# A change to a kernel

A Trainium2 kernel in raw Bass. Each change is traced through the code before it is run; then its result is given, and at the end why.

## The inputs

From the reference program:

~~~python
kernel_name = 'mk_flamingo_gated_d1_seqx_r2_bcf1f4'
~~~

The reference program's inputs, by name, type and shape:

~~~text
x: float32 [2, 1024, 2048]
ctx_4096: float32 [2, 2048, 2048]
g_xattn: float32 [1]
g_ffn: float32 [1]
L0_xattn_x1_scale: float32 [1]
L0_xattn_x1_zp: float32 [1]
L0_xattn_x2_scale: float32 [1]
L0_xattn_x2_zp: float32 [1]
L0_ffn_base_W: float32 [2048, 2048]
L0_ffn_router_W: float32 [8, 2048]
L0_ffn_lora_A: float32 [8, 2048, 16]
L0_ffn_lora_B: float32 [8, 16, 2048]
~~~

## The kernel

This version passes the check below.

~~~python
import concourse.bass as bass
from concourse import mybir
from contextlib import ExitStack
F32 = mybir.dt.float32
F32R = mybir.dt.float32r
BF16 = mybir.dt.bfloat16
F16 = mybir.dt.float16
U8 = mybir.dt.uint8
ALU = mybir.AluOpType
ACT = mybir.ActivationFunctionType
AX = mybir.AxisListType
P = 128
D = 2048
TOK = 2048
K = D // P
NW = 512
NB = D // NW
GT = 512
G = TOK // GT
M = GT // P
TILES = G * M
ITS = G * NB
E, R = 8, 16
ER = E * R
AR = ER + E
TOP_K = 2
SCALING = 2.0
EPS = 1e-5
MID = 128.0
PK = 4
CP = K // PK
CS = 3
WK = 2
WP = K // WK
WG = NB * WP
RING = 4
LEAD = 2 * RING
CHAIN_B = 54
KIB = 1024
UNIT_AT = {4 + 2 * u if u < M else 7 + u: u for u in range(M * ITS)}
TILE_AT = {2 * t if t < M else 16 * (t // M) - 5 + 3 * (t % M): t for t in range(TILES)}
PIECE_AT = dict(zip([0, 1, 2, 3, 5, 7, 8, 9] + list(range(11, 19)) + [27 + 3 * e // 2 for e in range(16)],
                    range(2 * NB * CP)))
SLOTS = max(UNIT_AT) + 3
B0 = 57
class Chain:
    def __init__(self, eng, sem, base=0):
        self.eng, self.sem, self.base, self.n = eng, sem, base, 0
    def __call__(self, ins, wait=True):
        self.n += 1
        ins.then_inc(self.sem, 1)
        if wait:
            self.eng.wait_ge(self.sem, self.base + self.n)
def build(nc, x, ctx, wt, ar, lb, scal, x1s, out):
    es = ExitStack()
    with es:
        top = nc.sbuf_base
        def at(name, off, shape, dt):
            return nc.alloc_sbuf_tensor_at(name, shape, dt, offset=off)
        def psum(name, shape, dt):
            return es.enter_context(nc.psum_tensor(name, shape, dt))
        def sem(name):
            return es.enter_context(nc.semaphore(name))
        XG0 = (top + 31) // 32 * 32
        XG1 = XG0 + 32 * KIB
        AT0 = XG1 + 32 * KIB
        AT1 = AT0 + 16 * KIB
        CTX = AT1 + 16 * KIB
        CST = CTX + 64 * KIB
        SMALL = CST + 28 * KIB
        LAST = SMALL + 22 * KIB
        xg = [at("x_group_even", XG0, [P, M, D], F32), at("x_group_odd", XG1, [P, M, D], F32)]
        aT = [at("aT_even", AT0, [P, K, GT], BF16), at("aT_odd", AT1, [P, K, GT], BF16)]
        ctxq = at("ctx_quant", CTX, [P, NB, K, NW], BF16)
        cst = [at(f"ctx_stage{s}", CST + 8 * KIB * s, [P, PK, NW], F32) for s in range(CS)]
        cu8 = [at(f"ctx_u8_{s}", CST + 24 * KIB + 2 * KIB * s, [P, PK, NW], U8) for s in range(2)]
        anat = at("a_rows", SMALL, [P, D], BF16)
        xu8 = at("x_u8", SMALL + 4 * KIB, [P, D], U8)
        csum = at("ctx_part_sums", SMALL + 6 * KIB, [P, NB, NW], F16)
        tree = at("ctx_tree_sums", SMALL + 10 * KIB, [P, K // 2, NW], F16)
        colb = [at(f"col_term{s}", SMALL + 18 * KIB + 2 * KIB * s, [P, NW], F32) for s in range(2)]
        wst = [at(f"w_stage{s}", AT0 + 4 * KIB * s, [P, WK * NW], F32) for s in range(RING)]
        wh = [at(f"w_hi{s}", XG1 + 8 * KIB * s, [P, WK * NW], F32R) for s in range(RING)]
        wl = [at(f"w_lo{s}", XG1 + 8 * KIB * s + 4 * KIB, [P, WK * NW], F32R) for s in range(RING)]
        hh = at("hT_hi", CTX, [P, K, GT], F32R)
        hl = at("hT_lo", CTX + 32 * KIB, [P, K, GT], F32R)
        arw = at("ar_hi_lo", CST, [P, K, 2, AR], F32R)
        bh = at("b_hi", AT1, [P, D], F32R)
        bl = at("b_lo", AT1 + 8 * KIB, [P, D], F32R)
        res = [at(f"residual{m}", SMALL + 2 * KIB * m, [P, NW], F32) for m in range(M)]
        mids = at("mid_scaled", SMALL + 8 * KIB, [P, M, E, R], F32)
        mth = at("midT_hi", SMALL + 10 * KIB, [P, GT], F32R)
        mtl = at("midT_lo", SMALL + 12 * KIB, [P, GT], F32R)
        mid = at("mid", SMALL + 14 * KIB, [P, M, AR], F32)
        rank = at("router_rank", SMALL + 17 * KIB, [P, M, E, E], F32)
        rankeq = at("router_rank_eq", SMALL + 18 * KIB, [P, M, E, E], F32)
        o = [LAST]
        def keep(name, shape, dt, size):
            off, o[0] = o[0], o[0] + (size + 31) // 32 * 32
            return at(name, off, shape, dt)
        idf = keep("identity_f32", [P, P], F32, 512)
        idb = keep("identity_bf16", [P, P], BF16, 256)
        ones = keep("ones_f16", [P, P], F16, 256)
        tri = keep("earlier_expert", [P, E, E], F32, 256)
        sc = keep("scalars", [P, 6], F32, 24)
        th = keep("gates", [P, 2], F32, 8)
        cst_ = keep("constants", [P, 8], F32, 32)
        st = keep("bn_chunks", [P, 4 * 6], F32, 96)
        st2 = keep("bn_chunks_group", [P, M, 4 * 6], F32, 384)
        mv = keep("mean_var", [P, M, 2], F32, 32)
        ve = keep("var_eps", [P, M], F32, 16)
        sd = keep("std", [P, M], F32, 16)
        rs = keep("rstd", [P, M], F32, 16)
        nt = keep("newton", [P, M], F32, 16)
        qs = keep("quant_scale_bias", [P, 4], F32, 16)
        asum = keep("a_row_sum", [P, 1], F32, 4)
        crow = keep("row_terms", [P, TILES], F32, 64)
        lg = keep("logits_minus_max", [P, M, E], F32, 128)
        ex = keep("exp_logits", [P, M, E], F32, 128)
        rk = keep("rank", [P, M, E], F32, 128)
        wsel = keep("expert_weights", [P, M, E], F32, 128)
        mx = keep("logit_max", [P, M], F32, 16)
        den = keep("weight_sum", [P, M], F32, 16)
        assert o[0] <= nc.sbuf_usable_end, (o[0], nc.sbuf_usable_end)
        s1, z1, s2, z2 = (sc[:, i:i + 1] for i in range(4))
        inv1, inv2, cg, d1, d2, cd1, cd2, ckd = (cst_[:, i:i + 1] for i in range(8))
        gate2 = th[:, 1:2]
        acc = [psum(f"acc{m}", [P, NW], F32) for m in range(M)]
        tpa = psum("aT_psum", [P, K, P], BF16)
        tpb = [tpa[:, 8 * s:8 * s + 8, :].rearrange("p a b -> p (a b)").bitcast(F32) for s in range(2)]
        colp = psum("col_psum", [P, NW], F32)
        acc0b = psum("acc0_odd", [P, NW], F32)
        def bank(j, m):
            return acc0b if m == 0 and j % 2 else acc[m]
        s_const = sem("s_const")
        s_gate = sem("s_gate")
        s_cst = sem("s_cst")
        s_id = sem("s_id")
        s_chain = sem("s_chain")
        x_in = [[sem(f"x_in{a}{m}") for m in range(M)] for a in range(2)]
        var_ready = sem("var_ready")
        std_ready = sem("std_ready")
        qs_ready = sem("qs_ready")
        xu8_ready = sem("xu8_ready")
        a_ready = sem("a_ready")
        tp_ready = sem("tp_ready")
        aT_ready = sem("aT_ready")
        xr_ready = sem("xr_ready")
        c_in = [sem(f"c_in{s}") for s in range(CS)]
        cu8_ready = sem("cu8_ready")
        c_conv = sem("c_conv")
        block_ready = sem("block_ready")
        col_ready = sem("col_ready")
        colb_ready = sem("colb_ready")
        pool_add = sem("pool_add")
        pe_unit = sem("pe_unit")
        x1_ready = sem("x1_ready")
        x1_stored = [sem(f"x1_stored{a}") for a in range(2)]
        s_chain_b = sem("s_chain_b")
        g_in = [sem(f"g_in{m}") for m in range(M)]
        xn_ready = sem("xn_ready")
        var2_ready = sem("var2_ready")
        std2_ready = sem("std2_ready")
        w_in = [sem(f"w_in{s}") for s in range(RING)]
        wh_ready = sem("wh_ready")
        wl_ready = sem("wl_ready")
        w_used = sem("w_used")
        t_ready = sem("t_ready")
        hh_ready = sem("hh_ready")
        hl_ready = sem("hl_ready")
        ar_done = sem("ar_done")
        ar_evac = sem("ar_evac")
        lg_ready = sem("lg_ready")
        ex_ready = sem("ex_ready")
        mids_ready = sem("mids_ready")
        mt_ready = sem("mt_ready")
        mth_ready = sem("mth_ready")
        mtl_ready = sem("mtl_ready")
        acc_done = sem("acc_done")
        r_in = [sem(f"r_in{m}") for m in range(M)]
        out_ready = sem("out_ready")
        out_stored = [sem(f"out_stored{m}") for m in range(M)]
        def rows(t, g, m, n):
            return t[bass.ds(g * GT + m * P, P), n * NW:(n + 1) * NW]
        def w_piece(X):
            Y = X % WG
            k0, n = WK * (Y % WP), Y // WP
            return wt[k0 * P:(k0 + WK) * P, n * NW:(n + 1) * NW].rearrange("(k p) n -> p k n", p=P)
        def lead_piece(i):
            return 4 * AR if i < RING else NW
        block = es.enter_context(nc.Block())
        @block.sync
        def _(sp):
            def load_x(t):
                g, m = t // M, t % M
                if g >= 2:
                    sp.wait_ge(x1_stored[g % 2], 16 * NB * (g // 2))
                sp.dma_start(xg[g % 2][:, m, :], x[t * P:(t + 1) * P, :]).then_inc(x_in[g % 2][m], 16)
            def load_ctx(q):
                c, p = q // CP, q % CP
                b, n = c // NB, c % NB
                if q >= CS:
                    sp.wait_ge(cu8_ready, q - CS + 1)
                src = ctx[b, p * PK * P:(p + 1) * PK * P, n * NW:(n + 1) * NW]
                sp.dma_start(cst[q % CS][:, :, :], src.rearrange("(k p) n -> p k n", p=P))\
                    .then_inc(c_in[q % CS], 16)
            def load_group(g):
                for m in range(M):
                    sp.dma_start(xg[0][:, m, :], x1s[bass.ds(g * GT + m * P, P), :])\
                        .then_inc(g_in[m], 16)
            def load_lead(i, slot):
                w = lead_piece(i)
                if i < RING:
                    src = ar[4 * i * P:4 * (i + 1) * P, :].rearrange("(k p) n -> p k n", p=P)
                    dst = wst[slot][:, 0:w].rearrange("p (k n) -> p k n", n=AR)
                else:
                    src, dst = lb[:, (i - RING) * NW:(i - RING + 1) * NW], wst[slot][:, 0:w]
                sp.dma_start(dst, src).then_inc(w_in[slot], 16)
            def load_w(X):
                sp.dma_start(wst[X % RING][:, :].rearrange("p (k n) -> p k n", n=NW), w_piece(X))\
                    .then_inc(w_in[X % RING], 16)
            def load_res(g, n):
                for m in range(M):
                    sp.dma_start(res[m][:, :], rows(x1s, g, m, n)).then_inc(r_in[m], 16)
            sp.dma_start(sc[:, :], scal).then_inc(s_const, 16)
            load_x(0)
            load_ctx(0)
            for s in range(1, SLOTS):
                if s in PIECE_AT:
                    load_ctx(PIECE_AT[s])
                if s in TILE_AT:
                    load_x(TILE_AT[s])
                if s == B0:
                    sp.wait_ge(x1_stored[0], 16 * NB * 2)
                    load_group(0)
                    sp.wait_ge(pe_unit, M * NB * (G - 1))
                    for r in range(RING):
                        load_lead(r, r)
            for a in range(2):
                sp.wait_ge(x1_stored[a], 16 * NB * 2)
            for X in range(RING):
                sp.wait_ge(wl_ready, X + 1)
                load_w(X)
            load_res(0, 0)
            for r in range(RING):
                sp.wait_ge(wl_ready, RING + r + 1)
                load_lead(RING + r, r)
            def group(g, last):
                for j in range(NB):
                    for q in range(WP):
                        X = WP * j + RING + q
                        if not (last and X >= WG):
                            sp.wait_ge(wl_ready, g * WG + (LEAD + X - RING + 1))
                            load_w(X)
                        if j == 0 and q == 0 and not last:
                            sp.wait_ge(t_ready, g * K + K)
                            load_group(g + 1)
                    if not (last and j == NB - 1):
                        for m in range(M):
                            sp.wait_ge(out_stored[m], g * (16 * NB) + 16 * (j + 1))
                        if j < NB - 1:
                            load_res(g, j + 1)
                        else:
                            load_res(g + 1, 0)
            with sp.Fori(0, G - 1) as g:
                group(g, False)
            group(G - 1, True)
            for m in range(M):
                sp.wait_ge(out_stored[m], 16 * ITS)
        @block.gpsimd
        def _(pool):
            pool.memset(idf[:, :], 0.0).then_inc(s_id, 1)
            pool.memset(idb[:, :], 0.0).then_inc(s_id, 1)
            pool.memset(ones[:, :], 1.0).then_inc(s_id, 1)
            pool.memset(tri[:, :, :], 1.0).then_inc(s_id, 1)
            pool.wait_ge(s_id, 4)
            for t in (idf, idb):
                pool.affine_select(out=t[:, :], in_=t[:, :], compare_op=ALU.not_equal, fill=1.0, base=0,
                                   pattern=[[-1, P]], channel_multiplier=1).then_inc(s_id, 1)
            pool.affine_select(out=tri[:, :, :], in_=tri[:, :, :], compare_op=ALU.is_gt, fill=0.0, base=0,
                               pattern=[[1, E], [-1, E]], channel_multiplier=0).then_inc(s_id, 1)
            def ctx_widen(q):
                c, p = q // CP, q % CP
                pool.wait_ge(cu8_ready, q + 1)
                if c >= NB:
                    pool.wait_ge(pe_unit, M * (c + 1))
                pool.tensor_scalar(ctxq[:, c % NB, PK * p:PK * (p + 1), :], cu8[q % 2][:, :, :], -MID, 1.0,
                                   ALU.add, ALU.mult).then_inc(c_conv, 1)
            def row_term(t):
                pool.wait_ge(a_ready, t + 1)
                tile = xg[(t // M) % 2][:, t % M, :]
                pool.tensor_scalar(tile, tile, crow[:, t:t + 1], 1.0, ALU.add, ALU.mult).then_inc(xr_ready, 1)
            def add_col_term(u):
                i, m = u // M, u % M
                g, n = i // NB, i % NB
                pool.wait_ge(colb_ready, i + 1)
                pool.wait_ge(xr_ready, M * g + m + 1)
                blk = xg[g % 2][:, m, n * NW:(n + 1) * NW]
                pool.tensor_tensor(blk, blk, colb[i % 2][:, :], ALU.add).then_inc(pool_add, 1)
            for s in range(SLOTS):
                if s in PIECE_AT:
                    ctx_widen(PIECE_AT[s])
                if s - 3 in TILE_AT:
                    row_term(TILE_AT[s - 3])
                if s - 1 in UNIT_AT:
                    add_col_term(UNIT_AT[s - 1])
        @block.scalar
        def _(act):
            act.wait_ge(s_const, 16)
            act.activation(th[:, :], sc[:, 4:6], ACT.Tanh).then_inc(s_gate, 1)
            def std(t):
                act.wait_ge(var_ready, t + 1)
                act.activation(sd[:, 0:1], ve[:, 0:1], ACT.Sqrt).then_inc(std_ready, 1)
            def x_to_u8(t):
                act.wait_ge(qs_ready, t + 1)
                if t >= 1:
                    act.wait_ge(a_ready, t)
                act.activation(xu8[:, :], xg[(t // M) % 2][:, t % M, :], ACT.Identity,
                               scale=qs[:, 0:1], bias=qs[:, 1:2]).then_inc(xu8_ready, 1)
            def ctx_to_u8(q):
                act.wait_ge(c_in[q % CS], 16 * (q // CS + 1))
                if q >= 2:
                    act.wait_ge(c_conv, q - 1)
                act.activation(cu8[q % 2][:, :, :], cst[q % CS][:, :, :], ACT.Identity,
                               scale=inv2, bias=z2).then_inc(cu8_ready, 1)
            def aT_copy(t):
                g, m = t // M, t % M
                act.wait_ge(tp_ready, t + 1)
                if g >= 2:
                    act.wait_ge(pe_unit, M * NB * (g - 1))
                act.activation(aT[g % 2][:, :, m * P:(m + 1) * P], tpa[:, :, :], ACT.Copy)\
                    .then_inc(aT_ready, 1)
            def store_x1(i):
                g, n = i // NB, i % NB
                act.wait_ge(x1_ready, M * (i + 1))
                dst = x1s[g * GT:(g + 1) * GT, n * NW:(n + 1) * NW].rearrange("(m p) n -> p m n", p=P)
                act.dma_start(dst, xg[g % 2][:, :, n * NW:(n + 1) * NW]).then_inc(x1_stored[g % 2], 16)
            act.wait_ge(s_cst, 1)
            for s in range(SLOTS):
                if s in PIECE_AT:
                    ctx_to_u8(PIECE_AT[s])
                if s - 1 in TILE_AT:
                    x_to_u8(TILE_AT[s - 1])
                if s - 3 in TILE_AT:
                    aT_copy(TILE_AT[s - 3])
                if s in TILE_AT:
                    std(TILE_AT[s])
                if UNIT_AT.get(s - 2, 0) % M == M - 1:
                    store_x1(UNIT_AT[s - 2] // M)
                if s == B0 + M:
                    act.wait_ge(var2_ready, 1)
                    act.activation(sd[:, :], ve[:, :], ACT.Sqrt).then_inc(std2_ready, 1)
                if s == B0 + M + 2:
                    for r in range(RING):
                        act.wait_ge(w_in[r], 16)
                        w = lead_piece(r)
                        act.activation(arw[:, 4 * r:4 * r + 4, 0, :],
                                       wst[r][:, 0:w].rearrange("p (k n) -> p k n", n=AR), ACT.Copy)\
                            .then_inc(wh_ready, 1)
            def w_hi(g, X, lead=LEAD):
                s = X % RING
                act.wait_ge(w_in[s], g * (16 * WG // RING) + 16 * ((lead + X) // RING + 1))
                if lead == LEAD:
                    act.wait_ge(w_used, g * WG + (X - RING + 1))
                act.activation(wh[s][:, :], wst[s][:, :], ACT.Copy).then_inc(wh_ready, 1)
            def b_hi(r):
                act.wait_ge(w_in[r], 16 * 3)
                act.activation(bh[:, r * NW:(r + 1) * NW], wst[r][:, 0:NW], ACT.Copy).then_inc(wh_ready, 1)
            def h_hi(g, k):
                act.wait_ge(t_ready, g * K + (k + 1))
                act.activation(hh[:, k, :], tpb[k % 2], ACT.Copy).then_inc(hh_ready, 1)
            for k in range(K):
                h_hi(0, k)
                if k % 2:
                    i = k // 2
                    if i == 0:
                        act.wait_ge(x1_stored[1], 16 * NB * 2)
                    if i < RING:
                        w_hi(0, i, lead=RING)
                    else:
                        b_hi(i - RING)
            def group(g, last):
                act.wait_ge(lg_ready, g + 1)
                act.activation(ex[:, :, :], lg[:, :, :], ACT.Exp).then_inc(ex_ready, 1)
                for j in range(NB):
                    for q in range(WP):
                        if j == 0 and q == 3:
                            act.wait_ge(mt_ready, g + 1)
                            act.activation(mth[:, :], colp[:, :], ACT.Copy).then_inc(mth_ready, 1)
                        if j == 1 and q == 4 and not last:
                            act.wait_ge(var2_ready, g + 2)
                            act.activation(sd[:, :], ve[:, :], ACT.Sqrt).then_inc(std2_ready, 1)
                        if j == NB - 1 and not last:
                            h_hi(g + 1, 2 * q)
                            h_hi(g + 1, 2 * q + 1)
                        X = WP * j + RING + q
                        if not (last and X >= WG):
                            w_hi(g, X)
                    for m in range(M):
                        act.wait_ge(out_ready, g * ITS + (M * j + m + 1))
                        act.dma_start(rows(out, g, m, j), res[m][:, :]).then_inc(out_stored[m], 16)
            with act.Fori(0, G - 1) as g:
                group(g, False)
            group(G - 1, True)
        @block.vector
        def _(dve):
            link = Chain(dve, s_chain)
            dve.wait_ge(s_const, 16)
            link(dve.reciprocal(inv1, s1))
            link(dve.reciprocal(inv2, s2))
            link(dve.tensor_scalar(d1, z1, -1.0, MID, ALU.mult, ALU.add))
            link(dve.tensor_scalar(d2, z2, -1.0, MID, ALU.mult, ALU.add))
            dve.wait_ge(s_gate, 1)
            link(dve.tensor_scalar(cg, th[:, 0:1], s1, s2, ALU.mult, ALU.mult))
            link(dve.tensor_scalar(cd1, cg, d1, None, ALU.mult))
            link(dve.tensor_scalar(cd2, cg, d2, None, ALU.mult))
            dve.tensor_scalar(ckd, cd1, d2, float(D), ALU.mult, ALU.mult).then_inc(s_cst, 1)
            dve.wait_ge(s_cst, 1)
            def chunk_stats(chain, chunks, src):
                for c in range(D // NW):
                    chain(dve.bn_stats(chunks[:, 6 * c:6 * c + 6], src[:, c * NW:(c + 1) * NW]), wait=c == D // NW - 1)
            def rstd(chain, w):
                chain(dve.reciprocal(rs[:, 0:w], sd[:, 0:w]))
                if w == 1:
                    chain(dve.scalar_tensor_tensor(out=nt[:, 0:1], in0=rs[:, 0:1], scalar=rs[:, 0:1],
                                                   in1=ve[:, 0:1], op0=ALU.mult, op1=ALU.mult))
                else:
                    chain(dve.tensor_tensor(nt[:, 0:w], rs[:, 0:w], rs[:, 0:w], ALU.mult))
                    chain(dve.tensor_tensor(nt[:, 0:w], nt[:, 0:w], ve[:, 0:w], ALU.mult))
                chain(dve.tensor_scalar(nt[:, 0:w], nt[:, 0:w], -0.5, 1.5, ALU.mult, ALU.add))
                chain(dve.tensor_tensor(rs[:, 0:w], rs[:, 0:w], nt[:, 0:w], ALU.mult))
            def x_stats(t):
                g, m = t // M, t % M
                dve.wait_ge(x_in[g % 2][m], 16 * (g // 2 + 1))
                chunk_stats(link, st[:, :], xg[g % 2][:, m, :])
                link(dve.bn_aggr(mv[:, 0, :], st[:, :]))
                dve.tensor_scalar(ve[:, 0:1], mv[:, 0, 1:2], EPS, None, ALU.add).then_inc(var_ready, 1)
            def x_scale(t):
                dve.wait_ge(std_ready, t + 1)
                rstd(link, 1)
                link(dve.tensor_scalar(qs[:, 0:1], rs[:, 0:1], inv1, None, ALU.mult))
                dve.scalar_tensor_tensor(out=qs[:, 1:2], in0=mv[:, 0, 0:1], scalar=qs[:, 0:1], in1=z1,
                                         op0=ALU.mult, op1=ALU.subtract, reverse1=True).then_inc(qs_ready, 1)
            def x_widen(t):
                dve.wait_ge(xu8_ready, t + 1)
                if t >= 1:
                    dve.wait_ge(tp_ready, t)
                link(dve.tensor_scalar(anat[:, :], xu8[:, :], -MID, 0.0, ALU.add, ALU.add,
                                       accum_out=asum[:, :]))
                dve.tensor_scalar(crow[:, t:t + 1], asum[:, :], cd2, ckd, ALU.mult, ALU.add)\
                    .then_inc(a_ready, 1)
            def ctx_sums(c):
                dve.wait_ge(c_conv, CP * (c + 1))
                src, w = ctxq[:, c % NB, :, :], K // 2
                while w:
                    dst = tree[:, 0:w, :] if w > 1 else csum[:, c % NB, :].unsqueeze(1)
                    ins = dve.tensor_tensor(dst, src[:, 0:w, :], src[:, w:2 * w, :], ALU.add)
                    if w > 1:
                        link(ins)
                    else:
                        ins.then_inc(block_ready, 1)
                    src, w = tree, w // 2
            def col_term(i):
                dve.wait_ge(col_ready, i + 1)
                if i >= 2:
                    dve.wait_ge(pool_add, M * (i - 1))
                dve.tensor_scalar(colb[i % 2][:, :], colp[:, :], cd1, None, ALU.mult)\
                    .then_inc(colb_ready, 1)
            def evac(u):
                i, m = u // M, u % M
                g, n = i // NB, i % NB
                dve.wait_ge(pe_unit, u + 1)
                dve.wait_ge(pool_add, u + 1)
                blk = xg[g % 2][:, m, n * NW:(n + 1) * NW]
                dve.scalar_tensor_tensor(out=blk, in0=acc[m][:, :], scalar=cg, in1=blk, op0=ALU.mult,
                                         op1=ALU.add).then_inc(x1_ready, 1)
            def group_stats(chain, g, m):
                dve.wait_ge(g_in[m], g * 16 + 16)
                chunk_stats(chain, st2[:, m, :], xg[0][:, m, :])
            def group_mean_var(chain, m):
                chain(dve.bn_aggr(mv[:, m, :], st2[:, m, :]))
            def group_var(chain):
                dve.tensor_scalar(ve[:, :], mv[:, :, 1], EPS, None, ALU.add).then_inc(var2_ready, 1)
            def normalise(chain, m):
                blk = xg[0][:, m, :]
                ins = dve.tensor_scalar(blk, blk, mv[:, m, 0:1], rs[:, m:m + 1], ALU.subtract, ALU.mult)
                if m == M - 1:
                    ins.then_inc(xn_ready, 1)
                else:
                    chain(ins)
            for s in range(SLOTS):
                if UNIT_AT.get(s - 1, 1) % M == 0:
                    col_term(UNIT_AT[s - 1] // M)
                if s - 2 in UNIT_AT:
                    evac(UNIT_AT[s - 2])
                if s - 1 in TILE_AT:
                    x_scale(TILE_AT[s - 1])
                if s - 2 in TILE_AT:
                    x_widen(TILE_AT[s - 2])
                if s in TILE_AT:
                    x_stats(TILE_AT[s])
                if PIECE_AT.get(s - 1, 0) % CP == CP - 1:
                    ctx_sums(PIECE_AT[s - 1] // CP)
                if B0 + 1 <= s <= B0 + M:
                    group_stats(link, 0, s - B0 - 1)
                    group_mean_var(link, s - B0 - 1)
                if s == B0 + M:
                    group_var(link)
                if s == B0 + M + 1:
                    dve.wait_ge(std2_ready, 1)
                    rstd(link, M)
                if B0 + M + 1 <= s <= B0 + 2 * M:
                    normalise(link, s - B0 - M - 1)
                if s == B0 + 2 * M + 1:
                    for r in range(RING):
                        dve.wait_ge(wh_ready, r + 1)
                        w = lead_piece(r)
                        dve.tensor_tensor(arw[:, 4 * r:4 * r + 4, 1, :],
                                          wst[r][:, 0:w].rearrange("p (k n) -> p k n", n=AR),
                                          arw[:, 4 * r:4 * r + 4, 0, :].bitcast(F32), ALU.subtract)\
                            .then_inc(wl_ready, 1)
            def w_lo(g, X, lead=LEAD):
                s = X % RING
                dve.wait_ge(wh_ready, g * WG + (lead + X + 1))
                dve.tensor_tensor(wl[s][:, :], wst[s][:, :], wh[s][:, :].bitcast(F32), ALU.subtract)\
                    .then_inc(wl_ready, 1)
            def b_lo(r):
                dve.wait_ge(wh_ready, LEAD + r + 1)
                cols = slice(r * NW, (r + 1) * NW)
                dve.tensor_tensor(bl[:, cols], wst[r][:, 0:NW], bh[:, cols].bitcast(F32), ALU.subtract)\
                    .then_inc(wl_ready, 1)
            def h_lo(g, k):
                dve.wait_ge(hh_ready, g * K + (k + 1))
                dve.tensor_tensor(hl[:, k, :], tpb[k % 2], hh[:, k, :].bitcast(F32), ALU.subtract)\
                    .then_inc(hl_ready, 1)
            for k in range(K):
                h_lo(0, k)
                if k % 2:
                    i = k // 2
                    if i < RING:
                        w_lo(0, i, lead=RING)
                    else:
                        b_lo(i - RING)
            def router(chain, g):
                for m in range(M):
                    dve.wait_ge(ar_done, g * M + (m + 1))
                    chain(dve.tensor_copy(mid[:, m, :], acc[m][:, 0:AR]), wait=m == M - 1)
                for m in range(M):
                    dve.tensor_tensor(mid[:, m, :], acc[m][:, AR:2 * AR], mid[:, m, :], ALU.add)\
                        .then_inc(ar_evac, 1)
                dve.wait_ge(ar_evac, g * M + M)
                L = mid[:, :, ER:AR]
                chain(dve.tensor_reduce(mx[:, :], L, AX.X, ALU.max))
                dve.tensor_tensor(lg[:, :, :], L, mx[:, :].unsqueeze(2).to_broadcast([P, M, E]),
                                  ALU.subtract).then_inc(lg_ready, 1)
                for m in range(M):
                    lj = mid[:, m, ER:AR].unsqueeze(1).to_broadcast([P, E, E])
                    le = mid[:, m, ER:AR].unsqueeze(2).to_broadcast([P, E, E])
                    chain(dve.tensor_tensor(rank[:, m, :, :], lj, le, ALU.is_gt))
                    chain(dve.tensor_tensor(rankeq[:, m, :, :], lj, le, ALU.is_equal))
                    chain(dve.tensor_tensor(rankeq[:, m, :, :], rankeq[:, m, :, :], tri[:, :, :], ALU.mult))
                chain(dve.tensor_tensor(rank[:, :, :, :], rank[:, :, :, :], rankeq[:, :, :, :], ALU.add))
                chain(dve.tensor_reduce(rk[:, :, :], rank[:, :, :, :], AX.X, ALU.add))
                dve.wait_ge(ex_ready, g + 1)
                chain(dve.scalar_tensor_tensor(out=wsel[:, :, :], in0=rk[:, :, :], scalar=float(TOP_K),
                                               in1=ex[:, :, :], op0=ALU.is_lt, op1=ALU.mult))
                chain(dve.tensor_reduce(den[:, :], wsel[:, :, :], AX.X, ALU.add))
                chain(dve.reciprocal(den[:, :], den[:, :]))
                chain(dve.scalar_tensor_tensor(out=wsel[:, :, :], in0=wsel[:, :, :], scalar=SCALING,
                                               in1=den[:, :].unsqueeze(2).to_broadcast([P, M, E]),
                                               op0=ALU.mult, op1=ALU.mult))
                for m in range(M):
                    ins = dve.tensor_tensor(mids[:, m, :, :],
                                            mid[:, m, 0:ER].rearrange("p (e r) -> p e r", r=R),
                                            wsel[:, m, :].unsqueeze(2).to_broadcast([P, E, R]), ALU.mult)
                    if m == M - 1:
                        ins.then_inc(mids_ready, 1)
                    else:
                        chain(ins)
            def group(g, last):
                chain = Chain(dve, s_chain_b, g * CHAIN_B)
                router(chain, g)
                for j in range(NB):
                    for q in range(WP):
                        if j == 0 and q == 3:
                            dve.wait_ge(mth_ready, g + 1)
                            dve.tensor_tensor(mtl[:, :], colp[:, :], mth[:, :].bitcast(F32), ALU.subtract)\
                                .then_inc(mtl_ready, 1)
                        if not last and j == 1:
                            if q < M:
                                group_stats(chain, g + 1, q)
                            if q == M + 1:
                                dve.wait_ge(std2_ready, g + 2)
                                rstd(chain, M)
                                for m in range(M):
                                    normalise(chain, m)
                        if j == NB - 1 and not last:
                            h_lo(g + 1, 2 * q)
                            h_lo(g + 1, 2 * q + 1)
                        X = WP * j + RING + q
                        if not (last and X >= WG):
                            w_lo(g, X)
                        if not last and j == 1 and q < M:
                            group_mean_var(chain, q)
                            if q == M - 1:
                                group_var(chain)
                    for m in range(M):
                        dve.wait_ge(acc_done, g * ITS + (M * j + m + 1))
                        dve.wait_ge(r_in[m], g * (16 * NB) + 16 * (j + 1))
                        dve.scalar_tensor_tensor(out=res[m][:, :], in0=bank(j, m)[:, :], scalar=gate2,
                                                 in1=res[m][:, :], op0=ALU.mult, op1=ALU.add)\
                            .then_inc(out_ready, 1)
                assert last or chain.n == CHAIN_B, chain.n
            with dve.Fori(0, G - 1) as g:
                group(g, False)
            group(G - 1, True)
        @block.tensor
        def _(pe):
            pe.wait_ge(s_id, 7)
            def transpose_a(t):
                pe.wait_ge(a_ready, t + 1)
                if t >= 1:
                    pe.wait_ge(aT_ready, t)
                for k in range(K):
                    ins = pe.transpose(tpa[:, k, :], anat[:, k * P:(k + 1) * P], idb[:, :])
                ins.then_inc(tp_ready, 1)
            def unit(u):
                i, m = u // M, u % M
                g, n = i // NB, i % NB
                c = NB * (g // 2) + n
                pe.wait_ge(c_conv, CP * (c + 1))
                pe.wait_ge(aT_ready, M * g + m + 1)
                if i >= 1:
                    pe.wait_ge(x1_ready, u - M + 1)
                for k in range(K):
                    ins = pe.matmul(acc[m][:, :], aT[g % 2][:, k, m * P:(m + 1) * P], ctxq[:, n, k, :],
                                    start=(k == 0), stop=(k == K - 1))
                ins.then_inc(pe_unit, 1)
                if m == 0:
                    pe.wait_ge(block_ready, c + 1)
                    if i >= 1:
                        pe.wait_ge(colb_ready, i)
                    pe.matmul(colp[:, :], ones[:, :], csum[:, n, :], start=True, stop=True)\
                        .then_inc(col_ready, 1)
            for s in range(SLOTS):
                if s in UNIT_AT:
                    unit(UNIT_AT[s])
                if s - 2 in TILE_AT:
                    transpose_a(TILE_AT[s - 2])
            def three(out_, lh, ll, rh, rl, first, final):
                pe.matmul(out_, lh, rh, start=first, stop=False)
                pe.matmul(out_, lh, rl, start=False, stop=False)
                return pe.matmul(out_, ll, rh, start=False, stop=final)
            def transpose_h(g, k):
                if k == 0:
                    pe.wait_ge(xn_ready, g + 1)
                if not (isinstance(g, int) and k < 2):
                    pe.wait_ge(hl_ready, g * K + (k - 1))
                for m in range(M):
                    ins = pe.transpose(tpb[k % 2][:, m * P:(m + 1) * P], xg[0][:, m, k * P:(k + 1) * P],
                                       idf[:, :])
                ins.then_inc(t_ready, 1)
            def tok(m):
                return slice(m * P, (m + 1) * P)
            def ar_slice(g, k):
                if k == 0:
                    pe.wait_ge(wl_ready, RING)
                pe.wait_ge(hl_ready, g * K + (k + 1))
                for m in range(M):
                    if k == 0:
                        if isinstance(g, int):
                            pe.wait_ge(x1_ready, M * (ITS - 1) + m + 1)
                        elif m > 0:
                            pe.wait_ge(out_ready, g * ITS + (m + 1 - M))
                    both = arw[:, k, :, :].rearrange("p s n -> p (s n)")
                    pe.matmul(acc[m][:, 0:2 * AR], hh[:, k, tok(m)], both, start=(k == 0), stop=False)
                    ins = pe.matmul(acc[m][:, 0:2 * AR], hl[:, k, tok(m)], both, start=False,
                                    stop=(k == K - 1))
                    if k == K - 1:
                        ins.then_inc(ar_done, 1)
            transpose_h(0, 0)
            transpose_h(0, 1)
            for k in range(K):
                ar_slice(0, k)
                if k + 2 < K:
                    transpose_h(0, k + 2)
            def group(g, last):
                for j in range(NB):
                    for q in range(WP):
                        X = WP * j + q
                        s = X % RING
                        pe.wait_ge(wl_ready, g * WG + (LEAD + X + 1))
                        for kk in range(WK):
                            k = WK * q + kk
                            cols = slice(kk * NW, (kk + 1) * NW)
                            for m in range(M):
                                if k == 0 and j == 0:
                                    pe.wait_ge(ar_evac, g * M + (m + 1))
                                elif k == 0 and m > 0:
                                    pe.wait_ge(out_ready, g * ITS + (M * (j - 1) + m + 1))
                                elif k == 0 and j > 1:
                                    pe.wait_ge(out_ready, g * ITS + (M * (j - 2) + 1))
                                ins = three(bank(j, m)[:, :], hh[:, k, tok(m)], hl[:, k, tok(m)],
                                            wh[s][:, cols], wl[s][:, cols], k == 0, False)
                            if kk == WK - 1:
                                ins.then_inc(w_used, 1)
                            if j == NB - 1 and not last:
                                transpose_h(g + 1, k)
                        if j == 0 and q == 3:
                            pe.wait_ge(mids_ready, g + 1)
                            for m in range(M):
                                ins = pe.transpose(colp[:, tok(m)],
                                                   mids[:, m, :, :].rearrange("p e r -> p (e r)"), idf[:, :])
                            ins.then_inc(mt_ready, 1)
                    cols = slice(j * NW, (j + 1) * NW)
                    if j == 0:
                        pe.wait_ge(mtl_ready, g + 1)
                    for m in range(M):
                        three(bank(j, m)[:, :], mth[:, tok(m)], mtl[:, tok(m)], bh[:, cols], bl[:, cols],
                              False, True).then_inc(acc_done, 1)
                if not last:
                    for k in range(K):
                        ar_slice(g + 1, k)
            with pe.Fori(0, G - 1) as g:
                group(g, False)
            group(G - 1, True)
def kernel(x, ctx_4096, g_xattn, g_ffn, L0_xattn_x1_scale, L0_xattn_x1_zp, L0_xattn_x2_scale,
           L0_xattn_x2_zp, L0_ffn_base_W, L0_ffn_router_W, L0_ffn_lora_A, L0_ffn_lora_B):
    import numpy as np
    import concourse.bacc as bacc
    from concourse.bass_utils import run_bass_kernel_spmd
    scal = [L0_xattn_x1_scale, L0_xattn_x1_zp, L0_xattn_x2_scale, L0_xattn_x2_zp, g_xattn, g_ffn]
    lora_a = np.transpose(np.asarray(L0_ffn_lora_A), (1, 0, 2)).reshape(D, ER)
    arrays = {
        "in_x": np.asarray(x).reshape(TOK, D),
        "in_ctx": np.asarray(ctx_4096),
        "in_wt": np.asarray(L0_ffn_base_W).T,
        "in_ar": np.concatenate([lora_a, np.asarray(L0_ffn_router_W).T], axis=1),
        "in_lb": np.asarray(L0_ffn_lora_B).reshape(ER, D),
        "in_scal": np.broadcast_to(np.concatenate([np.asarray(s).reshape(1) for s in scal])[None, :], (P, 6)),
    }
    arrays = {n: np.ascontiguousarray(a) for n, a in arrays.items()}
    nc = bacc.Bacc("TRN2", target_bir_lowering=False, num_devices=1, dynamic_dma_scratch_size=4096)
    args = [nc.dram_tensor(n, a.shape, F32, kind="ExternalInput").ap() for n, a in arrays.items()]
    args.append(nc.dram_tensor("x1_scratch", (TOK, D), F32, kind="Internal").ap())
    args.append(nc.dram_tensor("out_0", (TOK, D), F32, kind="ExternalOutput").ap())
    build(nc, *args)
    r = run_bass_kernel_spmd(nc, [arrays], core_ids=[0])
    return r.results[0]["out_0"].reshape(np.asarray(x).shape)
~~~

## The check

Each version is built for the chip and then run in the instruction-level simulator with its race detector on. The run must end, and the outputs must be finite and agree with the reference within bounds. A version can fail by a data race, a semaphore race, a deadlock, NaN or inf, wrong values, a read of memory that it has not written, or a refusal by the build. The simulator fills memory that was never written with NaN and refuses most reads of bytes that still belong to an earlier tile.

## Change 1, to the kernel above

~~~diff
--- before.py
+++ after.py
@@ -35,7 +35,7 @@
 WG = NB * WP
 RING = 4
 LEAD = 2 * RING
-CHAIN_B = 54
+CHAIN_B = 58
 KIB = 1024
 UNIT_AT = {4 + 2 * u if u < M else 7 + u: u for u in range(M * ITS)}
 TILE_AT = {2 * t if t < M else 16 * (t // M) - 5 + 3 * (t % M): t for t in range(TILES)}
@@ -43,6 +43,7 @@
                     range(2 * NB * CP)))
 SLOTS = max(UNIT_AT) + 3
 B0 = 57
+W_AT = {6: 0, 8: 1, 10: 2, 12: 3}
 class Chain:
     def __init__(self, eng, sem, base=0):
         self.eng, self.sem, self.base, self.n = eng, sem, base, 0
@@ -129,9 +130,11 @@
         tpa = psum("aT_psum", [P, K, P], BF16)
         tpb = [tpa[:, 8 * s:8 * s + 8, :].rearrange("p a b -> p (a b)").bitcast(F32) for s in range(2)]
         colp = psum("col_psum", [P, NW], F32)
-        acc0b = psum("acc0_odd", [P, NW], F32)
+        acc0b = psum("acc0_even", [P, NW], F32)
         def bank(j, m):
-            return acc0b if m == 0 and j % 2 else acc[m]
+            return acc0b if m == 0 and j % 2 == 0 else acc[m]
+        arp = [acc[0], colp, tpb[0], tpb[1]]
+        th0 = acc[1:]
         s_const = sem("s_const")
         s_gate = sem("s_gate")
         s_cst = sem("s_cst")
@@ -169,7 +172,6 @@
         hh_ready = sem("hh_ready")
         hl_ready = sem("hl_ready")
         ar_done = sem("ar_done")
-        ar_evac = sem("ar_evac")
         lg_ready = sem("lg_ready")
         ex_ready = sem("ex_ready")
         mids_ready = sem("mids_ready")
@@ -180,6 +182,8 @@
         r_in = [sem(f"r_in{m}") for m in range(M)]
         out_ready = sem("out_ready")
         out_stored = [sem(f"out_stored{m}") for m in range(M)]
+        def h_psum(g, k):
+            return th0[k % 3][:, :] if isinstance(g, int) else tpb[k % 2]
         def rows(t, g, m, n):
             return t[bass.ds(g * GT + m * P, P), n * NW:(n + 1) * NW]
         def w_piece(X):
@@ -236,11 +240,11 @@
                     sp.wait_ge(pe_unit, M * NB * (G - 1))
                     for r in range(RING):
                         load_lead(r, r)
-            for a in range(2):
-                sp.wait_ge(x1_stored[a], 16 * NB * 2)
             for X in range(RING):
                 sp.wait_ge(wl_ready, X + 1)
                 load_w(X)
+            for a in range(2):
+                sp.wait_ge(x1_stored[a], 16 * NB * 2)
             load_res(0, 0)
             for r in range(RING):
                 sp.wait_ge(wl_ready, RING + r + 1)
@@ -368,17 +372,15 @@
                 act.activation(bh[:, r * NW:(r + 1) * NW], wst[r][:, 0:NW], ACT.Copy).then_inc(wh_ready, 1)
             def h_hi(g, k):
                 act.wait_ge(t_ready, g * K + (k + 1))
-                act.activation(hh[:, k, :], tpb[k % 2], ACT.Copy).then_inc(hh_ready, 1)
+                act.activation(hh[:, k, :], h_psum(g, k), ACT.Copy).then_inc(hh_ready, 1)
             for k in range(K):
                 h_hi(0, k)
-                if k % 2:
-                    i = k // 2
-                    if i == 0:
+                if k in W_AT:
+                    if W_AT[k] == 0:
                         act.wait_ge(x1_stored[1], 16 * NB * 2)
-                    if i < RING:
-                        w_hi(0, i, lead=RING)
-                    else:
-                        b_hi(i - RING)
+                    w_hi(0, W_AT[k], lead=RING)
+            for i in range(RING):
+                b_hi(i)
             def group(g, last):
                 act.wait_ge(lg_ready, g + 1)
                 act.activation(ex[:, :, :], lg[:, :, :], ACT.Exp).then_inc(ex_ready, 1)
@@ -531,24 +533,21 @@
                     .then_inc(wl_ready, 1)
             def h_lo(g, k):
                 dve.wait_ge(hh_ready, g * K + (k + 1))
-                dve.tensor_tensor(hl[:, k, :], tpb[k % 2], hh[:, k, :].bitcast(F32), ALU.subtract)\
+                dve.tensor_tensor(hl[:, k, :], h_psum(g, k), hh[:, k, :].bitcast(F32), ALU.subtract)\
                     .then_inc(hl_ready, 1)
             for k in range(K):
                 h_lo(0, k)
-                if k % 2:
-                    i = k // 2
-                    if i < RING:
-                        w_lo(0, i, lead=RING)
-                    else:
-                        b_lo(i - RING)
+                if k in W_AT:
+                    w_lo(0, W_AT[k], lead=RING)
+            for i in range(RING):
+                b_lo(i)
             def router(chain, g):
                 for m in range(M):
                     dve.wait_ge(ar_done, g * M + (m + 1))
-                    chain(dve.tensor_copy(mid[:, m, :], acc[m][:, 0:AR]), wait=m == M - 1)
+                    chain(dve.tensor_copy(mid[:, m, :], arp[m][:, 0:AR]), wait=m == M - 1)
                 for m in range(M):
-                    dve.tensor_tensor(mid[:, m, :], acc[m][:, AR:2 * AR], mid[:, m, :], ALU.add)\
-                        .then_inc(ar_evac, 1)
-                dve.wait_ge(ar_evac, g * M + M)
+                    chain(dve.tensor_tensor(mid[:, m, :], arp[m][:, AR:2 * AR], mid[:, m, :], ALU.add),
+                          wait=m == M - 1)
                 L = mid[:, :, ER:AR]
                 chain(dve.tensor_reduce(mx[:, :], L, AX.X, ALU.max))
                 dve.tensor_tensor(lg[:, :, :], L, mx[:, :].unsqueeze(2).to_broadcast([P, M, E]),
@@ -598,7 +597,7 @@
                             h_lo(g + 1, 2 * q)
                             h_lo(g + 1, 2 * q + 1)
                         X = WP * j + RING + q
-                        if not (last and X >= WG):
+                        if q < WP - 1 and not (last and X >= WG):
                             w_lo(g, X)
                         if not last and j == 1 and q < M:
                             group_mean_var(chain, q)
@@ -610,6 +609,8 @@
                         dve.scalar_tensor_tensor(out=res[m][:, :], in0=bank(j, m)[:, :], scalar=gate2,
                                                  in1=res[m][:, :], op0=ALU.mult, op1=ALU.add)\
                             .then_inc(out_ready, 1)
+                    if not (last and j == NB - 1):
+                        w_lo(g, WP * (j + 1) + RING - 1)
                 assert last or chain.n == CHAIN_B, chain.n
             with dve.Fori(0, G - 1) as g:
                 group(g, False)
@@ -654,10 +655,14 @@
             def transpose_h(g, k):
                 if k == 0:
                     pe.wait_ge(xn_ready, g + 1)
-                if not (isinstance(g, int) and k < 2):
+                if not isinstance(g, int):
                     pe.wait_ge(hl_ready, g * K + (k - 1))
+                elif k >= 3:
+                    pe.wait_ge(hl_ready, k - 2)
+                else:
+                    pe.wait_ge(x1_ready, M * (ITS - 1) + k + 2)
                 for m in range(M):
-                    ins = pe.transpose(tpb[k % 2][:, m * P:(m + 1) * P], xg[0][:, m, k * P:(k + 1) * P],
+                    ins = pe.transpose(h_psum(g, k)[:, m * P:(m + 1) * P], xg[0][:, m, k * P:(k + 1) * P],
                                        idf[:, :])
                 ins.then_inc(t_ready, 1)
             def tok(m):
@@ -667,60 +672,75 @@
                     pe.wait_ge(wl_ready, RING)
                 pe.wait_ge(hl_ready, g * K + (k + 1))
                 for m in range(M):
-                    if k == 0:
+                    if k == 0 and m == 0:
                         if isinstance(g, int):
-                            pe.wait_ge(x1_ready, M * (ITS - 1) + m + 1)
-                        elif m > 0:
-                            pe.wait_ge(out_ready, g * ITS + (m + 1 - M))
+                            pe.wait_ge(x1_ready, M * (ITS - 1) + 1)
+                        else:
+                            pe.wait_ge(out_ready, g * ITS - (M - 1))
+                    if k == 0 and m == 1 and isinstance(g, int):
+                        pe.wait_ge(colb_ready, ITS)
+                    if k == 0 and m >= 2 and not isinstance(g, int):
+                        pe.wait_ge(hl_ready, g * K + (K - 3 + m))
                     both = arw[:, k, :, :].rearrange("p s n -> p (s n)")
-                    pe.matmul(acc[m][:, 0:2 * AR], hh[:, k, tok(m)], both, start=(k == 0), stop=False)
-                    ins = pe.matmul(acc[m][:, 0:2 * AR], hl[:, k, tok(m)], both, start=False,
+                    pe.matmul(arp[m][:, 0:2 * AR], hh[:, k, tok(m)], both, start=(k == 0), stop=False)
+                    ins = pe.matmul(arp[m][:, 0:2 * AR], hl[:, k, tok(m)], both, start=False,
                                     stop=(k == K - 1))
                     if k == K - 1:
                         ins.then_inc(ar_done, 1)
-            transpose_h(0, 0)
-            transpose_h(0, 1)
+            for k in range(3):
+                transpose_h(0, k)
             for k in range(K):
                 ar_slice(0, k)
-                if k + 2 < K:
-                    transpose_h(0, k + 2)
+                if k + 3 < K:
+                    transpose_h(0, k + 3)
             def group(g, last):
                 for j in range(NB):
+                    def w_product(m, kk):
+                        k, part = WK * q + kk, slice(kk * NW, (kk + 1) * NW)
+                        if k == 0 and j > 0 and m > 0:
+                            pe.wait_ge(out_ready, g * ITS + (M * (j - 1) + m + 1))
+                        elif k == 0 and j > 1:
+                            pe.wait_ge(out_ready, g * ITS + (M * (j - 2) + 1))
+                        return three(bank(j, m)[:, :], hh[:, k, tok(m)], hl[:, k, tok(m)],
+                                     wh[s][:, part], wl[s][:, part], k == 0, False)
                     for q in range(WP):
                         X = WP * j + q
                         s = X % RING
                         pe.wait_ge(wl_ready, g * WG + (LEAD + X + 1))
-                        for kk in range(WK):
-                            k = WK * q + kk
-                            cols = slice(kk * NW, (kk + 1) * NW)
+                        if q < WP - 1:
+                            for kk in range(WK):
+                                for m in range(M):
+                                    ins = w_product(m, kk)
+                                if kk == WK - 1:
+                                    ins.then_inc(w_used, 1)
+                                if j == NB - 1 and not last:
+                                    transpose_h(g + 1, WK * q + kk)
+                            if j == 0 and q == 3:
+                                pe.wait_ge(mids_ready, g + 1)
+                                for m in range(M):
+                                    ins = pe.transpose(colp[:, tok(m)],
+                                                       mids[:, m, :, :].rearrange("p e r -> p (e r)"),
+                                                       idf[:, :])
+                                ins.then_inc(mt_ready, 1)
+                        else:
+                            if j == 0:
+                                pe.wait_ge(mtl_ready, g + 1)
                             for m in range(M):
-                                if k == 0 and j == 0:
-                                    pe.wait_ge(ar_evac, g * M + (m + 1))
-                                elif k == 0 and m > 0:
-                                    pe.wait_ge(out_ready, g * ITS + (M * (j - 1) + m + 1))
-                                elif k == 0 and j > 1:
-                                    pe.wait_ge(out_ready, g * ITS + (M * (j - 2) + 1))
-                                ins = three(bank(j, m)[:, :], hh[:, k, tok(m)], hl[:, k, tok(m)],
-                                            wh[s][:, cols], wl[s][:, cols], k == 0, False)
-                            if kk == WK - 1:
-                                ins.then_inc(w_used, 1)
-                            if j == NB - 1 and not last:
-                                transpose_h(g + 1, k)
-                        if j == 0 and q == 3:
-                            pe.wait_ge(mids_ready, g + 1)
-                            for m in range(M):
-                                ins = pe.transpose(colp[:, tok(m)],
-                                                   mids[:, m, :, :].rearrange("p e r -> p (e r)"), idf[:, :])
-                            ins.then_inc(mt_ready, 1)
-                    cols = slice(j * NW, (j + 1) * NW)
-                    if j == 0:
-                        pe.wait_ge(mtl_ready, g + 1)
-                    for m in range(M):
-                        three(bank(j, m)[:, :], mth[:, tok(m)], mtl[:, tok(m)], bh[:, cols], bl[:, cols],
-                              False, True).then_inc(acc_done, 1)
+                                for kk in range(WK):
+                                    ins = w_product(m, kk)
+                                if m == M - 1:
+                                    ins.then_inc(w_used, 1)
+                                    if j == NB - 1 and not last:
+                                        transpose_h(g + 1, K - 2)
+                                        transpose_h(g + 1, K - 1)
+                                cols = slice(j * NW, (j + 1) * NW)
+                                three(bank(j, m)[:, :], mth[:, tok(m)], mtl[:, tok(m)],
+                                      bh[:, cols], bl[:, cols], False, True).then_inc(acc_done, 1)
                 if not last:
                     for k in range(K):
                         ar_slice(g + 1, k)
+                        if k == 0:
+                            pe.wait_ge(out_ready, g * ITS + ITS)
             with pe.Fori(0, G - 1) as g:
                 group(g, False)
             group(G - 1, True)
~~~

### Trace

1. The hunks, in order.
- `CHAIN_B` 54→58. `W_AT = {6:0, 8:1, 10:2, 12:3}` is new.
- `acc0b` now serves even j. `arp = [acc[0], colp, tpb[0], tpb[1]]` and `th0 = acc[1:]` are new.
- Semaphore `ar_evac` is removed. `h_psum(g, k)` picks `th0[k % 3]` for the int g, else `tpb[k % 2]`.
- SP: the four `load_w` move ahead of the `x1_stored` waits.
- ACT and DVE preludes: w pieces at k=6, 8, 10, 12, then the b pieces after all k.
- Router: reads `arp[m]`, and its four adds go through `chain`.
- DVE group: `w_lo` of q=7 moves behind the evacuations.
- PE: new waits in `transpose_h` and `ar_slice`, prelude depth 3, q=7 done m by m, and one `out_ready` wait after `ar_slice(g+1, 0)`.

2. Banks. acc takes 4, `tpa` is 16·128·2 = 4096 B = 2, colp 1, acc0b 1: eight, as before. Each `tpb` half is 8·128·2 = 2048 B, one whole bank. `arp[m][:, 0:2 * AR]` is 272 fp32 = 1088 B and fits. Its operand is an fp32 view. The Trainium skill's PSUM page requires fp32 matmul output and says that `first_mm` clears the whole bank; each of the four arp groups has its own bank, so no group clears another's bits.

3. Chain count. The router formerly chained 4 copies; the 4 adds were on `ar_evac`. Now there are 4 more, so 54+4 = 58, the asserted constant. The adds wait at m=3 on all eight, so `tensor_reduce` of `L` reads finished data. Each add has one PSUM input.

4. Prelude transposes into acc[1], acc[2], acc[3]. For k=0 the wait is `x1_ready` ≥ 60+0+2 = 62, which is evacuation of u=61, bank acc[1]. k=1 gives 63 (acc[2]) and k=2 gives 64 (acc[3]). For k=3, `hl_ready` ≥ 1 means `h_lo(0, 0)` is done, and that waited on `hh_ready`, so both readers of acc[1] are through. k=15 waits 13, which is k=12. All correct.

5. Prelude `ar_slice(0, 0)`. acc[0]: `x1_ready` ≥ 61, evacuation of u=60. colp: `colb_ready` ≥ 16, the last `col_term`. Does anything guard `tpb[0]` and `tpb[1]` against `aT_copy`? `unit(63)` on the same queue waited `aT_ready` ≥ 16, the last copy. Closed.

6. Can the prelude deadlock? PE at k needs `hl_ready` k+1, and transposes run three ahead. ACT at k=6 waits `x1_stored[1]` ≥ 128, whose stores it issued earlier itself, then `w_in[0]` ≥ 32. SP's `load_w(0)` needs `wl_ready` ≥ 1, given by DVE at slot 66 from the arw piece. DVE's `w_lo(0,0)` needs `wh_ready` 5. Nothing there waits on PE. `b_hi` needs `w_in` 48: `load_lead(4+r, r)` waits `wl_ready` 5+r, which is `w_lo(0, r)`. No cycle.

7. Is the earlier `load_w` free to write? wst covers AT0, all 16 KiB, where `aT_even` lived. SP has already passed `pe_unit` ≥ 48, so group 2's reads are over; the lead piece in each slot is released by `wl_ready` X+1. The wh/wl writes over XG1 still follow ACT's `x1_stored[1]` wait at `W_AT[k] == 0`, and `load_res` still follows both stored waits.

8. Group trip g=0, j=0. bank(0,0)=acc0b, never used before. Banks acc[1..3] held transposes up to k=15; `ar_slice(0, 15)` waited `hl_ready` ≥ 16. The router meanwhile reads acc[0], colp and the tpb halves, disjoint from PE's targets. At q=3 PE waits `mids_ready` ≥ 1 before it overwrites colp.

9. j=1, m=0 writes acc[0], and `w_product` has no wait there, since it requires j>1. Is the router's read over? `mids_ready` is incremented by the router's last instruction, behind its chained waits, and PE passed it at j=0 q=3. This closes it. m=1 waits out_ready 2. j=2, m=0 waits 1 (acc0b at j=0); j=3, m=0 waits 5 (acc[0] at j=1). These match `bank`.

10. q=7. X=8j+7 with `wl_ready` 8j+16 is unchanged. `w_product` reads q and s at call time, so both halves use the current slot. `w_used` fires on m=3, kk=1. The Trainium skill's TensorE page says MATMULs complete in program order, so every reader of the slot is finished. `mtl_ready` is waited before the first mth product at j=0; DVE produced it at q=3.

11. Transposes at j=3, q=7. Do they let hh be overwritten early? They follow all four m for k=14 and 15, so no product still needs those rows. Transpose 14 waits `hl_ready` (g+1)·16+13, supplied by `h_lo` 12; transpose 15 waits +14. DVE supplies both at q=6. DVE then waits for transposes 14 and 15 at q=7 before evacuating; PE's m=0..2 products need no evacuation there, so PE reaches them.

12. Moved `w_lo`. X=8(j+1)+3 = 8j+11, the same piece and order. ACT's `w_hi` for it waits `w_used` 8j+8, given in q=7, before ACT stores. Evacuation needs only `acc_done` and `r_in`. PE first needs the piece at j+1, q=3. In the last group j=3 is skipped, where X=35 ≥ 32; j=2 gives 27 and is made. SP's `load_w` waits for it only later, after `out_stored`. No cycle.

13. `ar_slice(g+1, 0)` in the loop. acc[0]: `(g+1)*ITS-3` = g·16+13, evacuation j=3, m=0. colp: its readers ended before `mtl_ready`. `tpb[0]`: 16(g+1)+15, `h_lo` 14. `tpb[1]`: +16, `h_lo` 15. Then `out_ready` g·16+16 clears acc[1..3] for the next j=0, and covers acc0b from j=2. DVE does those evacuations before router(g+1), without needing ar results, so the wait is met. Later transposes into tpb at j=3 follow `mids_ready` of that group.

14. b pieces: `bh`/`bl` are first read at j=0, q=7, behind `wl_ready` 16, beyond the four b counts 9..12. X=0 needs 9 and X=4 needs 13, the same numbering as before.

15. Weighing. No fault was found. The riskiest new access is PE writing acc[0] at j=1 with no wait of its own, after `ar_evac` was removed; `pe.wait_ge(mids_ready, g + 1)` closes it. The reuse of acc[1..3] at the next group is closed by `pe.wait_ge(out_ready, g * ITS + ITS)`. The forecast is that it passes; what risk remains is an overlooked order or a builder rule on the bitcast banks.

Verdict before the run: it passes the check (chance of passing: 90 in 100).

### Result

The version passed the check.

## Why change 1 passed

A near version failed with a data race:

~~~text
RaceCondition: Single-core race (core 0)
WRITE(hT_hi_77) without proper synchronization with prior op READ(hT_hi_77) which is PE instruction #2343, but this WRITE is only synchronized with PE instructions through #2341.
Prior Instruction I-6083 :  PE Matmult out=[dt.float32@acc1_set:[[512, 128], [1, 512]]] in=[dt.float32r@w_lo3_76_set:[[1024, 128], [1, 512]], dt.float32r@hT_hi_77_set+7296:[[8192, 128], [1, 128]]] start_tensor_calc=False stop_tensor_calc=False tile_size=(128, 128) tile_position=(0, 0) 
[cut]
~~~

From that version to this one:

~~~diff
--- before.py
+++ after.py
@@ -731,9 +731,10 @@
                                 if m == M - 1:
                                     ins.then_inc(w_used, 1)
+                                    if j == NB - 1 and not last:
+                                        transpose_h(g + 1, K - 2)
+                                        transpose_h(g + 1, K - 1)
                                 cols = slice(j * NW, (j + 1) * NW)
                                 three(bank(j, m)[:, :], mth[:, tok(m)], mtl[:, tok(m)],
                                       bh[:, cols], bl[:, cols], False, True).then_inc(acc_done, 1)
-                                if j == NB - 1 and not last and m < WK:
-                                    transpose_h(g + 1, WK * q + m)
                 if not last:
                     for k in range(K):
~~~

The easiest place to break is the reuse of `hT_hi` in `group` on PE. Change 1 runs q=7 one m at a time, so rows k=14 and k=15 of `hh` are read until the m=3 products. `transpose_h(g + 1, k)` raises `t_ready`, and that lets ACT's `h_hi` write `hh[:, k, :]`. This version issues both transposes under `if m == M - 1`, after all products with k=14 and 15.

The near version issued `transpose_h(g + 1, WK * q + m)` after m=0 and m=1. Its message names PE #2343, a matmul into `acc1` that reads `w_lo3` and `hT_hi+7296`. Since 7296 = 14·512 + 128, this is k=14, tok(1), so m=1. The write of `hT_hi` was ordered only through #2341. The writer is cut off; it is likely ACT's `h_hi(g+1, 14)`, released by the transpose after m=0.

The deciding rule comes from the code and the message: `t_ready` must come behind every read of the row it releases. The skill's TensorE page adds that MATMULs complete in program order, so the increment on the last transpose covers the earlier products. In the kernel before the change, `transpose_h(g + 1, k)` already stood after the loop over m.

On a chip. No chip run of this version is shown, and a pass in the simulator leaves that open.

The trace in hindsight. Step 11 decided it: it asks about early overwrite of `hh` and closes it with the transposes that "follow all four m for k=14 and 15". One false step, 6: "Nothing there waits on PE". DVE's `w_lo(0, 0)` stands behind `h_lo(0, 6)`, which needs `hh_ready` 7, hence `t_ready` 7 from PE. There is still no cycle: that transpose needs `hl_ready` 4 and `ar_slice` needs `wl_ready` 4 from the arw pieces. Step 15 ranks the `acc[0]` write as riskiest; the near run failed on `hT_hi`. The pass settles, for the checker, the doubts about order and about builder rules on the `tpb` banks.

To carry over. When a matmul loop is turned from k-outer to m-outer, check that each signal that lets another engine overwrite an operand row still comes after the last m that reads that row.
